# A change to a kernel

A Trainium2 kernel in raw Bass. Each change is traced through the code before it is run; then its result is given, and at the end why.

## The inputs

The reference program's inputs, by name, type and shape:

~~~text
L0_attn_x: float32 [8, 512, 128]
L0_attn_W_in: float32 [128, 1056]
L0_attn_A_log: float32 [32]
L0_attn_dt_bias: float32 [32]
L0_attn_B_norm_bias: float32 [1, 64]
L0_attn_C_norm_bias: float32 [1, 64]
L0_attn_W_out: float32 [256, 128]
L0_ffn_W_r: float32 [128, 128]
L0_ffn_W_k: float32 [128, 128]
L0_ffn_W_v: float32 [128, 128]
L0_ffn_mu_r: float32 [128]
L0_ffn_mu_k: float32 [128]
~~~

## The kernel

This version passes the check below. Parts that the changes do not touch are left out, as marked.

~~~python
from contextlib import ExitStack
import numpy as np
import concourse.bass as bass
from concourse import mybir
F32 = mybir.dt.float32
F32R = mybir.dt.float32r
I32 = mybir.dt.int32
ALU = mybir.AluOpType
ACT = mybir.ActivationFunctionType
AX_X = mybir.AxisListType.X
B, T, D = 8, 512, 128
L = 64
NC_ = T // L
NQ = B // 2
NT = NC_ * NQ
H, P, R, N = 32, 8, 2, 64
DI = H * P
G3 = R + 1
O_BC, O_Z, O_X, O_S = 0, G3 * N, G3 * N + DI, G3 * N + DI + DI * R
NS = 3 * H
WCOLS = O_S + NS
AK = 8
MAX_A = 68.0 / (0.5 * L / 2)
EPS_LN, EPS_RMS = 1e-5, 1e-6
SCALE2_INV = float(N * R)
MAGIC = 1.5 * 2.0 ** 23
TWO_PI_HI = 6.28125
TWO_PI_LO = float(2 * np.pi - 6.28125)
PI_IN = 3.1415925
MOM = 6
FLAG_AT = 6
# ... lines 32 to 47 stand in the diff
        "other": ~same,
        "late": ~same & (kl > mid),
        "early": ~same & (kl <= mid),
        "hot": (kl == m) & (m < L),
# ... lines 52 to 55 left out
def build(nc, x, w_in, a_log, dt_bias, bc_bias, w_out, w_r, w_k, w_v, mu, consts, out, force_general=False):
    ctx = ExitStack()
    with ctx:
        def sb(name, *shape, dt=F32):
            return ctx.enter_context(nc.sbuf_tensor(name, list(shape), dt))
        def sem(name):
            return ctx.enter_context(nc.semaphore(name))
# ... lines 63 to 66 left out
        def wait_past(eng, semaphore, value):
            if not isinstance(value, int) or value > 0:
                eng.wait_ge(semaphore, value)
        def steps(eng, n, body, first=1):
            for k in range(first):
                body(k)
            with eng.Fori(first, n) as k:
                body(k)
        x_all = sb("x_all", 128, NT, D)
        xnT_all = sb("xnT_all", 128, NT, 128)
        o_all = sb("o_all", 128, NT, D)
        w_sb = sb("w_sb", 128, WCOLS)
        cm = sb("cm", 128, len(CONSTS), 128)
# ... lines 80 to 85 left out
        dtb_sb = sb("dtb_sb", 128, H)
        negA = sb("negA", 128, H)
        bcb_sb = sb("bcb_sb", 128, G3 * N)
        flag = sb("flag", 128, 4)
        flag_i = sb("flag_i", 128, 1, dt=I32)
        th_all = sb("th_all", 128, NT, H)
# ... lines 92 to 98 stand in the diff
        f_all = sb("f_all", 128, NT, H)
        w2_all = sb("w2_all", 128, NT, 2, H)
        cs_all = sb("cs_all", 128, NT, 4 * H)
        ost_all = sb("ost_all", 128, NT, 6)
        ysq_all = sb("ysq_all", 128, NT, 1)
# ... lines 104 to 110 stand in the diff
        bank = [ps(n) for n in range(3)]
        scores = ctx.enter_context(nc.psum_tensor("scores", [128, R, 512], F32))
        bank += [scores[:, r, :] for r in range(R)] + [ps(n) for n in range(5, 8)]
        def c_(name):
            return cm[:, CONSTS.index(name), :]
        s_x = [sem(f"x_loaded{k}") for k in range(4)]
        s_w, s_wp = sem("w_scalars_loaded"), sem("w_in_loaded")
        s_w2 = sem("other_weights_loaded")
# ... lines 119 to 135 stand in the diff
        mdt = sb("mdt", 128, NT)
        def scratch(n):
            return o_all[:].rearrange("p t d -> p (t d)")[:, n * NT * H:(n + 1) * NT * H]\
                .rearrange("p (t h) -> p t h", h=H)
        pre3 = scratch(0)
        turns = scratch(1)
        ang = scratch(2)
# ... lines 143 to 148 stand in the diff
            return w2_all[:, bass.ds(n, 1)].rearrange("p t a h -> p (t a h)")
        def half(h):
            return slice(64 * h, 64 * h + 64)
        def carries(i):
            return not isinstance(i, int) or i < NT - NQ
        def flat(buf):
            return buf[:].rearrange("p t h -> p (t h)")
        x_hi = sb("x_hi", 128, 2, 128, dt=F32R)
        x_lo = sb("x_lo", 128, 2, 128, dt=F32R)
        w_hi = sb("w_hi", 128, O_S, dt=F32R)
        w_lo = sb("w_lo", 128, O_S, dt=F32R)
        s_split = sem("w_split")
# ... lines 161 to 163 left out
        zs = sb("zs", 128, NQ, DI)
        junk = sb("junk", 128, G3 * N)
        junk_y = sb("junk_y", 128, DI)
        msb = sb("msb", 128, 2, R)
        mse = sb("mse", 128, R)
# ... lines 169 to 175 left out
        sp = sb("sp", 128, DI)
        y = sb("y", 128, 2, DI)
        yt = sb("yt", 128, 2, 128)
        oh = sb("oh", 128, 128)
        xk = sb("xk", 128, DI * R)
        fk = sb("fk", 128, H)
        sk = sb("sk", 128, DI)
        yk = sb("yk", 128, DI)
        names = ("x_hi x_lo zbc_ps x_ps bc_ready rotated bc_turned x_silu z_silu sq_done mse_ready rb_ready w_ready "
                 "zec_ready x1_ready xg_ready t_ps t_sb sg_ps sg_ready p_ps p_added st_ready inter_ps y_ps y_ready ysq_done "
                 "yt_ps yt_sb o_ps o_sb ost_done st_zero weights").split()
        S = {n: sem(n) for n in names}
        G = {n: sem("g_" + n) for n in ("oh x1k fk_ps fk_sb s1 y_ps yk p_ps st zero own".split())}
        fst = sb("fst", 128, 2 * NQ, 6)
        fmo = sb("fmo", 128, 6, 2 * NQ)
# ... lines 191 to 207 left out
        C = {n: sem("c_" + n) for n in cnames}
        s_mix = sem("mixing_weights")
        stored = sem("stored")
        fac_v, fac_p = sem("factors_vector"), sem("factors_pool")
# ... lines 212 to 223 left out
        def moments(dve, stats, mo, n, chain, base, eps):
            n = n if isinstance(n, slice) else slice(0, n)
            even, odd = stats[:, n, 1], stats[:, n, 4]
            nc.vector.tensor_tensor(mo[:, 0, n], even, odd, ALU.add).then_inc(chain, 1)
            nc.vector.tensor_tensor(mo[:, 1, n], even, odd, ALU.subtract).then_inc(chain, 1)
            nc.vector.tensor_tensor(mo[:, 2, n], stats[:, n, 2], stats[:, n, 5], ALU.add).then_inc(chain, 1)
            dve.wait_ge(chain, base + 2)
            nc.vector.tensor_tensor(mo[:, 3, n], mo[:, 1, n], mo[:, 1, n], ALU.mult).then_inc(chain, 1)
            dve.wait_ge(chain, base + 4)
            nc.vector.scalar_tensor_tensor(out=mo[:, 4, n], in0=mo[:, 3, n], scalar=float(D // 4),
                                           in1=mo[:, 2, n], op0=ALU.mult, op1=ALU.add).then_inc(chain, 1)
            dve.wait_ge(chain, base + 5)
            nc.vector.tensor_scalar(mo[:, 5, n], mo[:, 4, n], 1.0 / D, float(eps), ALU.mult, ALU.add).then_inc(chain, 1)
        block = ctx.enter_context(nc.Block())
        @block.sync
        def _(sp_):
            for c in range(NC_):
# ... lines 241 to 255 stand in the diff
                    sp_.dma_start(
                        out.rearrange("(q h) (c l) d -> h c l q d", h=2, l=L)[h, bass.ds(c, 1)]
                        .rearrange("a l q d -> (a l) q d"),
                        o_all[64 * h:64 * h + 64, bass.ds(c * NQ, NQ)]).then_inc(stored, 16)
# ... lines 260 to 284 stand in the diff
                    pool.wait_ge(S["x_ps"], n - 1)
                    pool.wait_ge(S["zbc_ps"], n - 1)
                nc.gpsimd.tensor_tensor(x_lo[:, par], at(xnT_all, n), x_hi[:, par].bitcast(F32),
# ... lines 288 to 307 stand in the diff
                if not isinstance(n, int) or n >= 2:
                    pool.wait_ge(S["xg_ready"], n - 1)
                if isinstance(n, int) and n == 0:
                    pool.wait_ge(S["weights"], 2)
                nc.gpsimd.tensor_tensor(wx[:, par].rearrange("p a (h r) -> p (a h) r", r=R),
                                        w2_of(n).unsqueeze(2).broadcast_to([128, 2 * H, R]),
                                        rb[:, par].unsqueeze(1).broadcast_to([128, 2 * H, R]),
                                        ALU.mult).then_inc(S["w_ready"], 1)
# ... lines 316 to 328 left out
            def factors(c):
                cols = slice(c * 2 * NQ, (c + 1) * 2 * NQ)
                nc.gpsimd.tensor_tensor(tokc[:, 7, cols], tokc[:, 6, cols], halfn[:, 0:2 * NQ],
                                        ALU.pow).then_inc(fac_p, 1)
            def step(n, q, general):
                if within(n + 3) and not (isinstance(n, int) and n + 3 < 2):
                    lower_part(n + 3, (q + 3) % 2)
                if within(n + 2):
                    early(n + 2, q % 2)
                    decayed_z(n + 2, (q + 2) % NQ)
                if not general and within(n) and carries(n):
                    state(n, q)
                if isinstance(n, int) and 0 <= n - (NT - NQ) < NC_ // 2 - 1:
                    pool.wait_ge(fac_v, FAC_POW)
                    factors(n - (NT - NQ))
                if isinstance(n, int) and n == NT - 1:
                    pool.wait_ge(C["mom"], MOM)
                    rstd2(0)
            def rstd2(k):
                wait_past(pool, C["normed"], k * NQ)
                nc.gpsimd.tensor_tensor(frs[:, 0:NQ], fmo[:, 5, 0:NQ], halfn[:, 0:NQ], ALU.pow).then_inc(C["pow"], 1)
# ... lines 350 to 378 left out
            def chunk(k, par):
# ... lines 380 to 389 left out
                if isinstance(k, int) and k == 1:
                    pool.wait_ge(fac_v, 2 * FAC_POW)
# ... lines 392 to 394 left out
        def _(act):
            act.wait_ge(s_a, 32)
            nc.scalar.activation(negA[:], negA[:], ACT.Exp).then_inc(s2, 1)
            def copy_in(n, par):
                if not isinstance(n, int) or n >= 2:
# ... lines 400 to 436 stand in the diff
                nc.scalar.activation(dt, dt, ACT.Ln).then_inc(s2, 1)
            act.wait_ge(prep, FLAG_AT)
            nc.scalar.activation(halfpi[:, 1:2], halfpi[:, 0:1], ACT.Exp).then_inc(s_warm, 1)
            for j in range(2):
                act.wait_ge(p2, P_CUM[j])
                nc.scalar.activation(ec_all[:, 16 * j:16 * j + 16].rearrange("p t h -> p (t h)"), bank[4 + j][:],
                                     ACT.Exp, scale=flag[:, 0:1]).then_inc(s2, 1)
                nc.scalar.activation(eg_all[:, 16 * j:16 * j + 16].rearrange("p t h -> p (t h)"), bank[4 + j][:],
                                     ACT.Exp, scale=flag[:, 1:2]).then_inc(s2, 1)
# ... lines 446 to 453 left out
            def cos_sin(j, slots=range(4)):
                t = slice(16 * j, 16 * j + 16)
                act.wait_ge(v2, ANG_AT[j])
                for slot in slots:
                    src, scale, bias = ((turns, -1.0, halfpi[:, 0:1]), (ang_in, -1.0, 0.0), (ang_in, 1.0, 0.0),
                                        (turns, -1.0, halfpi[:, 0:1]))[slot]
                    nc.scalar.activation(cs_all[:, t, slot * H:slot * H + H], src[:, t], ACT.Sin, scale=scale,
                                         bias=bias).then_inc(s2, 1)
            cos_sin(0)
            def squares(n, par):
                act.wait_ge(S["bc_ready"], n + 1)
                if not isinstance(n, int) or n >= 2:
                    act.wait_ge(S["rb_ready"], n - 1)
                act.wait_ge(S["sq_done"], n)
                for r in range(R):
                    cols = slice(2 * r * N, (2 * r + 1) * N)
                    nc.scalar.activation(junk[:, cols], bank[0][:, cols], ACT.Square,
                                         scale=float(N) ** -0.5, accum_out=msb[:, par, r:r + 1])
                nc.scalar.activation(junk[:, N:2 * N], bank[0][:, N:2 * N], ACT.Square, scale=float(N) ** -0.5,
# ... lines 473 to 484 stand in the diff
                                     ACT.Copy).then_inc(S["t_sb"], 1)
            def late_yt(i):
                act.wait_ge(S["yt_ps"], i + 1)
                act.wait_ge(S["o_ps"], i)
                nc.scalar.activation(yt[:].rearrange("p k m -> p (k m)"), bank[6][:, 0:DI], ACT.Copy).then_inc(S["yt_sb"], 1)
# ... lines 490 to 494 left out
            def late_o(i):
                act.wait_ge(S["o_ps"], i + 1)
                nc.scalar.activation(at(o_all, i), bank[6][:, DI:DI + D], ACT.Copy).then_inc(S["o_sb"], 1)
            def step(n, q):
                if within(n - 2):
                    late_o(n - 2)
                if within(n + 1):
                    x_gate(n + 1)
                    turned(n + 1, (q + 1) % 2)
                if within(n + 3) and not (isinstance(n, int) and n + 3 < 2):
                    copy_in(n + 3, (q + 3) % 2)
                if within(n - 1):
                    late_yt(n - 1)
                if within(n + 2):
                    squares(n + 2, q % 2)
                    z_gate(n + 2, (q + 2) % NQ)
                if within(n - 1):
                    late_ysq(n - 1, (q + 1) % 2)
            act.wait_ge(S["st_zero"], 2)
            for n in range(-2, NQ):
                step(n, n % NQ)
# ... lines 516 to 567 left out
                    nc.scalar.activation(ka[:], kr[:], ACT.Square).then_inc(C["k_act"], 1)
            chunks(act, chunk)
        @block.tensor
# ... lines 571 to 592 stand in the diff
                pe.wait_ge(S["x_lo"], n + 1)
                pe.wait_ge(S["z_silu"], n)
                for k, (a, b) in enumerate(parts):
                    mm = nc.tensor.matmul(bank[0][:, 0:O_X], a[:, par], b[:, 0:O_X], start=(k == 0), stop=(k == 2))
                mm.then_inc(S["zbc_ps"], 1)
            def project_x(n, par):
                pe.wait_ge(S["x_hi"], n + 1)
                pe.wait_ge(S["x_lo"], n + 1)
                pe.wait_ge(S["xg_ready"], n)
# ... lines 602 to 609 stand in the diff
            lf = la_all[:].rearrange("p t h -> p (t h)")
            E = NQ * H
            for j in range(2):
# ... lines 613 to 620 stand in the diff
                nc.tensor.matmul(bank[2 + j][:], c_("late"), lf[:, 512 * j:512 * j + 512], start=True, stop=False)
                nc.tensor.matmul(bank[2 + j][:, 0:w], c_("early"), lf[:, 512 * j + E:512 * j + E + w], start=False,
                                 stop=True).then_inc(p2, 1)
            def angle_sums(j):
                pe.wait_ge(v2, MT_AT)
                nc.tensor.matmul(bank[6 + j][:], c_("tri"), mt[:, 512 * j:512 * j + 512], start=True, stop=False)
                pe.wait_ge(v2, PRE_AT - NC_ // 2 * (1 - j))
                nc.tensor.matmul(bank[6 + j][:], c_("ones"), pre[:, 512 * j:512 * j + 512], start=False,
                                 stop=True).then_inc(p2, 1)
# ... lines 630 to 635 stand in the diff
                for k in range(2):
                    mm = nc.tensor.transpose(bank[2][:, 128 * k:128 * k + 128],
                                             turned_bc[:, q, k:k + 2].rearrange("p g n -> p (g n)"), c_("ident"))
                mm.then_inc(S["t_ps"], 1)
# ... lines 640 to 645 stand in the diff
                                              bt[half(r), par, 1 - r, half(h)], start=True, stop=True)
                mm.then_inc(S["sg_ps"], 1)
            def rx(buf, r):
                return buf.rearrange("p (h r e) -> p r h e", r=R, e=P)[:, r]
            def new_state(r, q, x):
                for h in range(2):
                    mm = nc.tensor.matmul(bank[5][half(1 - h), 0:DI], turned_bc[half(h), q, 2 * r], rx(x, r)[half(h)],
                                          start=(r == 0), stop=(r == R - 1))
                return mm
            def from_state(par, state, stop):
                for h in range(2):
                    mm = nc.tensor.matmul(bank[7][half(h), 0:DI], bt[half(1 - h), par, h, half(h)], state[half(1 - h)],
                                          start=True, stop=stop)
                return mm
            def within_chunk(a, r, x, start, stop):
                for h in range(2):
                    mm = nc.tensor.matmul(bank[7][half(h), 0:DI], sg[half(h), a, r], rx(x, r)[half(h)], start=start,
# ... lines 663 to 690 left out
                    nc.tensor.matmul(scores[:, 1, 0:1], c_("ident"), one[:], start=True, stop=True)
# ... lines 692 to 717 left out
            def y_turn(i, par):
                pe.wait_ge(S["y_ready"], i + 1)
                pe.wait_ge(S["o_sb"], i)
                for k in range(2):
                    mm = nc.tensor.transpose(bank[6][:, k * 128:k * 128 + 128], y[:, par, k * 128:k * 128 + 128],
                                             c_("ident"))
                mm.then_inc(S["yt_ps"], 1)
            def y_out(i):
                pe.wait_ge(S["yt_sb"], i + 1)
                for k in range(2):
                    mm = nc.tensor.matmul(bank[6][:, DI:DI + D], yt[:, k], wo_sb[:, k], start=(k == 0), stop=(k == 1))
                mm.then_inc(S["o_ps"], 1)
            def step(n, general):
                q, par, other = n % NQ, n % 2, (n + 1) % 2
                if 0 < n + 1 < NT:
                    project_x(n + 1, other)
                if n + 1 < NT:
                    turn(n + 1, (n + 1) % NQ)
                if n + 2 < NT:
                    project_bc(n + 2, par)
                if within(n) and not general:
                    inter(n, q, par)
                if within(n - 1):
                    y_turn(n - 1, other)
                if within(n):
                    (mix_general if general else mix)(n, q, par)
                if n + 1 < NT:
                    score(n + 1, other)
                if within(n - 1):
                    y_out(n - 1)
            def tiles(general):
                for n in range(-1, NT + 1):
                    step(n, general)
            pe.wait_ge(s_w2, 16 * 6)
            pe.wait_ge(s_split, 2)
            pe.wait_ge(prep, FLAG_AT)
            pe.wait_ge(s2, F_AT)
# ... lines 755 to 759 left out
            def chunk(k, par):
                if has(k):
                    wait_past(pe, C["shifted"], k)
                    for q in range(NQ):
                        pe.wait_ge(C["normed"], k * NQ + q + 1)
                        mm = nc.tensor.transpose(bank[0][:, q * 128:q * 128 + 128], xn2[:, q], c_("ident"))
                    mm.then_inc(C["tr_ps"], 1)
                if has(k, 1):
                    pe.wait_ge(C["k_act"], k)
                    wait_past(pe, C["f"], (k - 1) * NQ)
                    for q in range(NQ):
                        mm = nc.tensor.matmul(bank[3][:, q * D:q * D + D], ka[:, q * 128:q * 128 + 128], wv_half[:],
# ... lines 772 to 784 left out
                for q in range(NQ):
                    nc.tensor.matmul(bank[2][:, q * D:q * D + D], cur[:, q * 128:q * 128 + 128], w_cur[:, 1],
                                     start=True, stop=False)
                    mm = nc.tensor.matmul(bank[2][:, q * D:q * D + D], prev[:, q * 128:q * 128 + 128], w_prev[:, 1],
                                          start=False, stop=True)
                mm.then_inc(C["r_ps"], 1)
# ... lines 791 to 793 left out
        def _(dve):
            vec = nc.vector
            def first_stats(k):
# ... lines 797 to 825 stand in the diff
            vec.tensor_scalar(flag[:, 0:1], flag[:, 2:3], -1.0 if force_general else MAX_A, None, ALU.is_le)\
                .then_inc(prep, 1)
# ... lines 828 to 831 left out
            vec.memset(halfpi[:, 0:1], float(np.pi / 2)).then_inc(prep, 1)
            dve.wait_ge(s_w2, 16 * 6)
            vec.tensor_scalar(one_less_mu[:], mu_sb[:], -1.0, 1.0, ALU.mult, ALU.add).then_inc(s_mix, 1)
# ... lines 835 to 841 left out
            def link(ins, value=None):
                chain[0] += 1
                ins.then_inc(v2, 1)
                assert value in (None, chain[0]), (value, chain[0])
# ... lines 846 to 859 stand in the diff
                link(vec.tensor_scalar(dt, dt, 1e-4, 0.5, ALU.max, ALU.min), CLIP_AT - 1 + j)
            for j in range(2):
                dve.wait_ge(v2, CLIP_AT - 1 + j)
                link(vec.tensor_tensor(la_all[:, tiles_of(j)], dt_all[:, tiles_of(j)],
# ... lines 864 to 870 stand in the diff
            for c in range(1, NC_):
                dve.wait_ge(v2, chain[0])
                n = link(vec.tensor_tensor(pre3[:, NQ * c:NQ * c + NQ], pre3[:, NQ * c - NQ:NQ * c],
                                           th_all[:, NQ * c - NQ:NQ * c], ALU.add))
            assert n == PRE_AT, n
            def whole_turns(j):
                cols = cols_of(j)
                tf, af = flat(turns)[:, cols], flat(ang)[:, cols]
                dve.wait_ge(p2, P_ANG[j])
# ... lines 880 to 894 left out
            def cosine_angles(j):
                af = flat(ang)[:, cols_of(j)]
                vec.scalar_tensor_tensor(out=flat(turns)[:, cols_of(j)], in0=af, scalar=-1.0, in1=af, op0=ALU.mult,
                                         op1=ALU.max).then_inc(v2, 1)
# ... lines 899 to 902 left out
            cosine_angles(0)
            chain[0] = ANG_AT[0]
# ... lines 905 to 912 stand in the diff
                vec.tensor_tensor(bc[:], bank[0][:, 0:G3 * N], bcb_sb[:], ALU.mult).then_inc(S["bc_ready"], 1)
            def rotations(n, q):
                dve.wait_ge(S["bc_ready"], n + 1)
                vec.tensor_tensor(rot[:], bc[:].rearrange("p (g a n) -> p g a n", g=G3, a=2).unsqueeze(3)
                                  .broadcast_to([128, G3, 2, 2, H]),
                                  at(cs_all, n).rearrange("p (a j n) -> p a j n", a=2, j=2).unsqueeze(1)
                                  .broadcast_to([128, G3, 2, 2, H]), ALU.mult).then_inc(S["rotated"], 1)
                dve.wait_ge(S["rotated"], n + 1)
# ... lines 921 to 950 left out
            def tokens_general(i, q, par):
# ... lines 952 to 954 left out
                def token(t):
                    n = i * L + t
                    hot = cm[:, CONSTS.index("hot"), bass.ds(t, 1) if not isinstance(t, int) else slice(t, t + 1)]
                    wait_past(dve, G["fk_ps"], n)
                    vec.tensor_scalar(oh[:], c_("other"), hot, None, ALU.mult).then_inc(G["oh"], 1)
# ... lines 960 to 975 left out
                    vec.tensor_tensor(st[:, q], bank[5][:, 0:DI], sk[:], ALU.add).then_inc(G["st"], 1)
                steps(dve, L, token, first=1 if isinstance(i, int) and i == 0 else 0)
                dve.wait_ge(G["yk"], (i + 1) * L)
            def stats(i):
                vec.bn_stats(at(ost_all, i), at(o_all, i)).then_inc(S["ost_done"], 1)
            def factor_terms(t, base):
                moments(dve, ost_all, tokc, t, fac_v, base, 0.0)
# ... lines 983 to 992 stand in the diff
                    i = k * NQ + q
                    mm = vec.scalar_tensor_tensor(out=x_all[:, i], in0=o_all[:, i], scalar=tokc[:, 7, i:i + 1],
                                                  in1=x_all[:, i], op0=ALU.mult, op1=ALU.add)
                mm.then_inc(C["x1_first"], 1)
            def stats2(k):
                for q in range(NQ):
                    vec.bn_stats(fst[:, q], at(x_all, k * NQ + q)).then_inc(C["stats"], 1)
# ... lines 1000 to 1012 left out
            def step(n, q, general):
                if within(n - 1):
                    if general:
                        tokens_general(n - 1, (q - 1) % NQ, (q + 1) % 2)
                    elif carries(n - 1):
                        state(n - 1, (q - 1) % NQ)
                    gated(n - 1, (q - 1) % NQ, (q + 1) % 2, general)
                if within(n):
                    mask(n)
                if within(n - 3):
                    dve.wait_ge(S["o_sb"], n - 2)
                    stats(n - 3)
                if isinstance(n, int) and n == NT - NQ:
                    dve.wait_ge(S["ost_done"], NT - 2 * NQ)
                    dve.wait_ge(S["ysq_done"], NT - 2 * NQ)
                    factor_terms(slice(0, NT - 2 * NQ), 0)
                if isinstance(n, int) and n == NT - 3:
                    residual(0)
                if isinstance(n, int) and n == NT - 2:
                    dve.wait_ge(C["x1_first"], 1)
                    stats2(0)
                if isinstance(n, int) and n == NT - 1:
                    dve.wait_ge(C["stats"], NQ)
                    moments(dve, fst, fmo, NQ, C["mom"], 0, EPS_LN)
                if isinstance(n, int) and n == NT:
                    norm_bias(0)
                    residual(1)
                    dve.wait_ge(C["x1_first"], 2)
                    stats2(1)
                if within(n + 1):
                    weighted_x(n + 1, (q + 1) % 2, 0)
                if within(n + 2) and not (isinstance(n, int) and n == -2):
                    biased(n + 2)
                if within(n + 1):
                    weighted_x(n + 1, (q + 1) % 2, 1)
                if within(n + 2):
                    rotations(n + 2, (q + 2) % NQ)
# ... lines 1050 to 1146 left out
~~~

## The check

Each version is built for the chip and then run in the instruction-level simulator with its race detector on. The run must end, and the outputs must be finite and agree with the reference within bounds. A version can fail by a data race, a semaphore race, a deadlock, NaN or inf, wrong values, a read of memory that it has not written, or a refusal by the build. The simulator fills memory that was never written with NaN and refuses most reads of bytes that still belong to an earlier tile. The race detector takes semaphore waits and drains, with what follows from them, as order. Queue order serves between TensorE's matmuls and transposes, except in the row-tile case below; on another engine it does not order a compute instruction's write after an earlier compute instruction's read, whatever the distance. It also counts as data races, when nothing orders them, two engines on one PSUM bank and 32-partition quadrant, reads included; two matmuls from different row tiles of one tiling mode into one bank and quadrant; and two Pool instructions in which different Q7 cores both read or both write the same 16 partitions, the cores being counted from each operand's start partition. A wait on an engine's compute instruction covers its earlier compute instructions. Most reads of SBUF or PSUM bytes last written under another tensor's name are refused, padding included.

## Change 1, to the kernel above

~~~diff
--- before.py
+++ after.py
@@ -32,16 +32,21 @@
 S_A, S_LN, S_CUM, F_AT, TABLES_AT = 1, 3, 7, 10, 19
 MIN_AT, SIG_AT, CLIP_AT, LA_AT, DTSUM_AT, MT_AT, PRE_AT = 2, 3, 5, 7, 8, 9, 17
 ANG_AT = (23, 29)
-G_AT, B_AT, WSUM_AT = 2, 5, 6
+G_AT, B_AT = 2, 4
+P_NEXT = (7, 8)
+FIRST_MOM = 5
 P_CUM, P_DECAY, P_ANG = (1, 2), (3, 5), (4, 6)
 FAC_POW = MOM + 3
-CONSTS = ["ident", "masks", "tri", "ones", "centre", "other", "late", "early", "hot"]
+CONSTS = ["ident", "centring", "shift", "edge", "masks", "tri", "ones", "centre", "other", "late", "early", "hot"]
 def constants():
     k, m = np.arange(128)[:, None], np.arange(128)[None, :]
     same, kl, ml = k // L == m // L, k % L, m % L
     mid = L // 2 - 1
     mats = {
         "ident": k == m,
+        "centring": (k == m) - 1.0 / D,
+        "shift": same & (kl == ml + 1),
+        "edge": same & (kl == 0) & (ml == L - 1),
         "masks": np.where(m < L, kl < ml, kl == ml),
         "tri": same & (kl <= ml),
         "ones": same,
@@ -92,7 +97,7 @@
         dt_all = sb("dt_all", 128, NT, H)
         g_all = sb("g_all", 128, NT, H)
         b_all = sb("b_all", 128, NT, H)
-        bnext = sb("bnext", 128, NT, H)
+        s_all = sb("s_all", 128, NT, NS)
         la_all = sb("la_all", 128, NT, H)
         ec_all = sb("ec_all", 128, NT, H)
         eg_all = sb("eg_all", 128, NT, H)
@@ -104,7 +109,9 @@
         csq_all = sb("csq_all", 128, NT, 1)
         tokc = sb("tokc", 128, 8, NT)
         halfn = sb("halfn", 128, 8)
-        epst = sb("epst", 128, 4)
+        rs_all = sb("rs_all", 128, NT)
+        eps_all = sb("eps_all", 128, NT)
+        w_s = sb("w_s", 128, NS)
         one = sb("one", 128, 1)
         def ps(n):
             return ctx.enter_context(nc.psum_tensor(f"bank{n}", [128, 512], F32))
@@ -119,17 +126,15 @@
         s_a = sem("decay_inputs_loaded")
         s_c, s_c2 = sem("identity_loaded"), sem("consts_loaded")
         s_ones = sem("fills_done")
-        s_bn = sem("next_b_shifted")
         prep = sem("prep_vector")
         bn8 = sb("bn8", 128, 2, AK, 6)
-        mo8 = sb("mo8", 128, 2, 6, AK)
-        mean8 = sb("mean8", 128, 2, AK)
-        rs8 = sb("rs8", 128, 2, AK)
-        xn8 = sb("xn8", 128, AK, D)
-        xt8 = sb("xt8", 128, AK, 128)
-        a_st, a_mo, a_me, a_rs, a_xn, a_tr, a_ev, a_mm, a_sm, a_kept, a_dt, a_exp = (sem(n) for n in (
-            "a_stats", "a_moments", "a_means", "a_rstd", "a_normed", "a_transposed", "a_evacuated", "a_projected",
-            "a_lam_theta", "a_kept", "a_dt", "a_exp"))
+        mo8 = sb("mo8", 128, 2, 5, AK)
+        a_st, a_mo, a_rs, a_tr, a_ev, a_mm, a_scaled, a_tanh, a_dt, a_exp = (sem(n) for n in (
+            "a_stats", "a_moments", "a_rstd", "a_transposed", "a_evacuated", "a_projected", "a_scaled", "a_tanh",
+            "a_dt", "a_exp"))
+        s_eps = sem("eps_scaled")
+        s_ws, s_wc = sem("w_scalars_centred"), sem("w_in_centred")
+        TURN_BANKS = (0, 1, 4, 5)
         v2, s2, p2, g2 = (sem("tables_" + n) for n in ("vector", "scalar", "tensor", "pool"))
         s_warm = sem("exp_table_loaded")
         halfpi = sb("halfpi", 128, 2)
@@ -143,6 +148,8 @@
         ang_in = scratch(3)
         def within(n):
             return not isinstance(n, int) or 0 <= n < NT
+        def of_tile(buf, n):
+            return buf[:, n:n + 1] if isinstance(n, int) else buf[:, bass.ds(n, 1)]
         def w2_of(n):
             if isinstance(n, int):
                 return w2_all[:, n].rearrange("p a h -> p (a h)")
@@ -241,15 +248,11 @@
                 for h in range(2):
                     sp_.dma_start(x_all[64 * h:64 * h + 64, NQ * c:NQ * c + NQ, :],
                                   x.rearrange("(q h) (c l) d -> h c l q d", h=2, l=L)[h, c]).then_inc(s_x[c // 2], 16)
-            sp_.dma_start(cm[:, 1:], consts[:, 128:].rearrange("p (n m) -> p n m", m=128)).then_inc(s_c2, 16)
             sp_.dma_start(w_sb[:, 0:O_S], w_in[:, 0:O_S]).then_inc(s_wp, 16)
+            sp_.dma_start(cm[:, 2:], consts[:, 256:].rearrange("p (n m) -> p n m", m=128)).then_inc(s_c2, 16)
             for dst, src in ((wo_sb[:], w_out.rearrange("(k p) n -> p k n", p=128)), (wr_sb[:], w_r), (wk_sb[:], w_k),
                              (wv_sb[:], w_v), (mu_sb[:], mu), (bcb_sb[:], bc_bias.partition_broadcast(128))):
                 sp_.dma_start(dst, src).then_inc(s_w2, 16)
-            sp_.wait_ge(g2, B_AT)
-            for h in range(2):
-                sp_.dma_start(bnext[64 * h:64 * h + L - 1], b_all[64 * h + 1:64 * h + L]).then_inc(s_bn, 16)
-                sp_.dma_start(bnext[64 * h + L - 1:64 * h + L, 0:NT - NQ], b_all[64 * h:64 * h + 1, NQ:]).then_inc(s_bn, 16)
             with sp_.Fori(0, NC_) as c:
                 sp_.wait_ge(C["outv"], (c + 1) * NQ)
                 for h in range(2):
@@ -260,25 +263,19 @@
             sp_.wait_ge(stored, 2 * 16 * NC_)
         @block.gpsimd
         def _(pool):
-            pool.dma_start(cm[:, 0], consts[:, 0:128]).then_inc(s_c, 16)
+            pool.dma_start(cm[:, 0:2], consts[:, 0:256].rearrange("p (n m) -> p n m", m=128)).then_inc(s_c, 16)
             pool.dma_start(w_sb[:, O_S:], w_in[:, O_S:]).then_inc(s_w, 16)
             pool.dma_start(negA[:], a_log.partition_broadcast(128)).then_inc(s_a, 16)
             pool.dma_start(dtb_sb[:], dt_bias.partition_broadcast(128)).then_inc(s_a, 16)
             nc.gpsimd.memset(halfn[:], -0.5).then_inc(s_ones, 1)
-            nc.gpsimd.memset(epst[:], EPS_RMS).then_inc(s_ones, 1)
             nc.gpsimd.memset(one[:], 1.0).then_inc(s_ones, 1)
             nc.gpsimd.memset(st[:], 0.0).then_inc(S["st_zero"], 1)
             nc.gpsimd.memset(curT[:, 1], 0.0).then_inc(S["st_zero"], 1)
-            pool.wait_ge(s_ones, 3)
+            pool.wait_ge(s_ones, 2)
             for k in range(NT // AK):
-                pool.wait_ge(a_mo, (k + 1) * MOM)
-                if k >= 2:
-                    pool.wait_ge(a_xn, (k - 1) * AK)
-                nc.gpsimd.tensor_tensor(rs8[:, k % 2], mo8[:, k % 2, 5, :], halfn[:, 0:AK], ALU.pow).then_inc(a_rs, 1)
-            pool.wait_ge(s_wp, 16)
-            nc.gpsimd.tensor_copy(w_hi[:], w_sb[:, 0:O_S]).then_inc(s_split, 1)
-            pool.wait_ge(s_split, 1)
-            nc.gpsimd.tensor_tensor(w_lo[:], w_sb[:, 0:O_S], w_hi[:].bitcast(F32), ALU.subtract).then_inc(s_split, 1)
+                pool.wait_ge(a_mo, (k + 1) * FIRST_MOM)
+                nc.gpsimd.tensor_tensor(rs_all[:, k * AK:k * AK + AK], eps_all[:, k * AK:k * AK + AK], halfn[:, 0:AK],
+                                        ALU.pow).then_inc(a_rs, 1)
             def lower_part(n, par):
                 pool.wait_ge(S["x_hi"], n + 1)
                 if not isinstance(n, int) or n >= 2:
@@ -288,20 +285,20 @@
                                         ALU.subtract).then_inc(S["x_lo"], 1)
             lower_part(0, 0)
             lower_part(1, 1)
+            pool.wait_ge(v2, PRE_AT)
             for j in range(2):
                 t = slice(16 * j, 16 * j + 16)
-                pool.wait_ge(v2, CLIP_AT - 1 + j)
                 nc.gpsimd.tensor_tensor(g_all[:, t], b_all[:, t], dt_all[:, t], ALU.mult).then_inc(g2, 1)
-            nc.gpsimd.memset(bnext[:, NT - NQ:], 0.0).then_inc(g2, 1)
             for j in range(2):
                 t = slice(16 * j, 16 * j + 16)
                 pool.wait_ge(g2, 1 + j)
                 nc.gpsimd.tensor_tensor(b_all[:, t], dt_all[:, t], g_all[:, t], ALU.subtract).then_inc(g2, 1)
-            pool.wait_ge(s_bn, 4 * 16)
-            nc.gpsimd.tensor_tensor(bnext[:], bnext[:], g_all[:], ALU.add).then_inc(g2, 1)
             def early(n, par):
                 pool.wait_ge(S["sq_done"], n + 1)
-                nc.gpsimd.tensor_tensor(mse[:], msb[:, par], epst[:, 0:R], ALU.add).then_inc(S["mse_ready"], 1)
+                if isinstance(n, int) and n == 0:
+                    pool.wait_ge(s_eps, 1)
+                nc.gpsimd.tensor_tensor(mse[:], msb[:, par], of_tile(eps_all, n).broadcast_to([128, R]), ALU.add)\
+                    .then_inc(S["mse_ready"], 1)
                 pool.wait_ge(S["mse_ready"], n + 1)
                 nc.gpsimd.tensor_tensor(rb[:, par], mse[:], halfn[:, 0:R], ALU.pow).then_inc(S["rb_ready"], 1)
                 pool.wait_ge(S["rb_ready"], n + 1)
@@ -400,37 +397,35 @@
                     act.wait_ge(S["x_ps"], n - 1)
                     act.wait_ge(S["zbc_ps"], n - 1)
                     act.wait_ge(S["x_lo"], n - 1)
+                if isinstance(n, int) and n < 2:
+                    act.wait_ge(a_ev, 1)
                 nc.scalar.activation(x_hi[:, par], at(xnT_all, n), ACT.Copy).then_inc(S["x_hi"], 1)
-            def lam_theta(k, j):
-                act.wait_ge(a_mm, k * 2 + j + 1)
-                ps = bank[2 + j][:, 0:4 * NS].rearrange("p (t s) -> p t s", t=4)
-                t = bass.ds(k * AK + 4 * j, 4)
-                nc.scalar.activation(b_all[:, t], ps[:, :, H:2 * H], ACT.Tanh, scale=0.5).then_inc(a_sm, 1)
-                nc.scalar.activation(th_all[:, t], ps[:, :, 2 * H:], ACT.Copy).then_inc(a_sm, 1)
+            def evacuate(n):
+                act.wait_ge(a_tr, n + 1)
+                nc.scalar.activation(xnT_all[:, 4 * n:4 * n + 4], bank[TURN_BANKS[n % 4]][:], ACT.Copy).then_inc(a_ev, 1)
+            def tanh_lam(k):
+                act.wait_ge(a_scaled, 2 * (k + 1))
+                t = slice(k * AK, k * AK + AK)
+                nc.scalar.activation(b_all[:, t], s_all[:, t, H:2 * H], ACT.Tanh, scale=0.5).then_inc(a_tanh, 1)
             def exp_dt(k):
-                act.wait_ge(a_dt, (k + 1) * 2)
-                dt = dt_all[:, bass.ds(k * AK, AK)]
+                act.wait_ge(a_dt, k + 1)
+                dt = dt_all[:, k * AK:k * AK + AK]
                 nc.scalar.activation(dt, dt, ACT.Exp).then_inc(a_exp, 1)
-            def first_phase(k):
-                for j in range(2):
-                    act.wait_ge(a_tr, k * 2 + j + 1)
-                    wait_past(act, a_mm, k * 2 + j - 1)
-                    wait_past(act, a_kept, k * 2 + j - 1)
-                    nc.scalar.activation(xt8[:, 4 * j:4 * j + 4], bank[j][:], ACT.Copy).then_inc(a_ev, 1)
-                def keep(j):
-                    act.wait_ge(a_ev, k * 2 + j + 1)
-                    nc.scalar.activation(xnT_all[:, bass.ds(k * AK + 4 * j, 4)], xt8[:, 4 * j:4 * j + 4],
-                                         ACT.Copy).then_inc(a_kept, 1)
-                keep(0)
-                keep(1)
-                if not (isinstance(k, int) and k == 0):
-                    exp_dt(k - 1)
-                lam_theta(k, 0)
-                lam_theta(k, 1)
-            steps(act, NT // AK, first_phase)
+            act.wait_ge(s_ws, 1)
+            nc.scalar.activation(w_s[:], bank[6][:, 0:NS], ACT.Copy).then_inc(s_ws, 1)
+            for n in range(2 * NT // AK):
+                evacuate(n)
+                if n in (4, 6):
+                    tanh_lam(n // 2 - 2)
+                    exp_dt(n // 2 - 2)
+            for j in range(2):
+                act.wait_ge(s_wc, j + 1)
+                nc.scalar.activation(w_hi[:, 480 * j:480 * j + 480], bank[6 + j][:, 0:480], ACT.Copy).then_inc(s_split, 1)
             copy_in(0, 0)
             copy_in(1, 1)
-            exp_dt(NT // AK - 1)
+            for k in (2, 3):
+                tanh_lam(k)
+                exp_dt(k)
             for j in range(2):
                 act.wait_ge(v2, MIN_AT - 1 + j)
                 dt = dt_all[:, 16 * j:16 * j + 16]
@@ -473,12 +468,13 @@
                                      accum_out=at(csq_all, n)).then_inc(S["sq_done"], 1)
             def x_gate(n):
                 act.wait_ge(S["x_ps"], n + 1)
-                nc.scalar.activation(bank[1][:], bank[1][:], ACT.Silu).then_inc(S["x_silu"], 1)
+                nc.scalar.activation(bank[1][:], bank[1][:], ACT.Silu, scale=of_tile(rs_all, n)).then_inc(S["x_silu"], 1)
             def z_gate(n, q):
                 act.wait_ge(S["zbc_ps"], n + 1)
                 if not isinstance(n, int) or n >= NQ:
                     act.wait_ge(S["y_ready"], n - NQ + 1)
-                nc.scalar.activation(zs[:, q], bank[0][:, O_Z:O_Z + DI], ACT.Silu).then_inc(S["z_silu"], 1)
+                nc.scalar.activation(zs[:, q], bank[0][:, O_Z:O_Z + DI], ACT.Silu, scale=of_tile(rs_all, n))\
+                    .then_inc(S["z_silu"], 1)
             def turned(n, par):
                 act.wait_ge(S["t_ps"], n + 1)
                 nc.scalar.activation(bt[:, par].rearrange("p g m -> p (g m)"), bank[2][:, 0:2 * 128],
@@ -571,22 +567,34 @@
         def _(pe):
             pe.wait_ge(s_c, 16)
             pe.wait_ge(s_w, 16)
-            def first_phase(k):
-                for j in range(2):
-                    wait_past(pe, a_ev, k * 2 + j - 1)
-                    for t in range(4 * j, 4 * j + 4):
-                        pe.wait_ge(a_xn, k * AK + t + 1)
-                        mm = nc.tensor.transpose(bank[j][:, (t % 4) * 128:(t % 4) * 128 + 128], xn8[:, t], c_("ident"))
-                    mm.then_inc(a_tr, 1)
-                for j in range(2):
-                    pe.wait_ge(a_ev, k * 2 + j + 1)
-                    wait_past(pe, a_sm, (k * 2 + j - 1) * 2)
-                    wait_past(pe, a_dt, k * 2 + j - 1)
-                    for t in range(4 * j, 4 * j + 4):
-                        mm = nc.tensor.matmul(bank[2 + j][:, (t % 4) * NS:(t % 4) * NS + NS], xt8[:, t], w_sb[:, O_S:],
-                                              start=True, stop=True)
-                    mm.then_inc(a_mm, 1)
-            steps(pe, NT // AK, first_phase)
+            nc.tensor.matmul(bank[6][:, 0:NS], c_("centring"), w_sb[:, O_S:], start=True, stop=True).then_inc(s_ws, 1)
+            def turn_x(n):
+                pe.wait_ge(s_x[n // 2], 64)
+                wait_past(pe, a_ev, n - 3)
+                for t in range(4 * n, 4 * n + 4):
+                    mm = nc.tensor.transpose(bank[TURN_BANKS[n % 4]][:, (t % 4) * 128:(t % 4) * 128 + 128], x_all[:, t],
+                                             c_("ident"))
+                mm.then_inc(a_tr, 1)
+            def project_scalars(n):
+                pe.wait_ge(a_ev, n + 1)
+                wait_past(pe, a_scaled, n - 1)
+                for t in range(4 * n, 4 * n + 4):
+                    mm = nc.tensor.matmul(bank[2 + n % 2][:, (t % 4) * NS:(t % 4) * NS + NS], xnT_all[:, t], w_s[:],
+                                          start=True, stop=True)
+                mm.then_inc(a_mm, 1)
+            def centre_w(j):
+                pe.wait_ge(s_wp, 16)
+                nc.tensor.matmul(bank[6 + j][:, 0:480], c_("centring"), w_sb[:, 480 * j:480 * j + 480], start=True,
+                                 stop=True).then_inc(s_wc, 1)
+            turn_x(0)
+            turn_x(1)
+            pe.wait_ge(s_ws, 2)
+            for n in range(2 * NT // AK):
+                if n + 2 < 2 * NT // AK:
+                    turn_x(n + 2)
+                project_scalars(n)
+            for j in range(2):
+                centre_w(j)
             parts = ((x_hi, w_hi), (x_hi, w_lo), (x_lo, w_hi))
             def project_bc(n, par):
                 pe.wait_ge(S["x_hi"], n + 1)
@@ -602,8 +610,7 @@
                 for k, (a, b) in enumerate(parts):
                     mm = nc.tensor.matmul(bank[1][:], a[:, par], b[:, O_X:O_S], start=(k == 0), stop=(k == 2))
                 mm.then_inc(S["x_ps"], 1)
-            pe.wait_ge(s_split, 2)
-            pe.wait_ge(a_ev, 2 * NT // AK)
+            pe.wait_ge(s_split, 4)
             project_x(0, 0)
             project_bc(0, 0)
             pe.wait_ge(s_c2, 16)
@@ -613,8 +620,7 @@
                 pe.wait_ge(v2, LA_AT - 1 + j)
                 nc.tensor.matmul(bank[4 + j][:], c_("centre"), lf[:, 512 * j:512 * j + 512], start=True,
                                  stop=True).then_inc(p2, 1)
-            pe.wait_ge(a_sm, 4 * NT // AK)
-            pe.wait_ge(a_dt, 2 * NT // AK)
+            pe.wait_ge(a_scaled, 2 * NT // AK)
             mt, pre = flat(th_all), flat(pre3)
             def decay_to_next(j):
                 w = 512 if j == 0 else 512 - E
@@ -630,6 +636,16 @@
             for j in range(2):
                 decay_to_next(j)
                 angle_sums(j)
+            bf, gf = flat(b_all), flat(g_all)
+            for j in range(2):
+                w = 512 if j == 0 else 512 - E
+                pe.wait_ge(g2, B_AT)
+                pe.wait_ge(s2, S_CUM)
+                nc.tensor.matmul(bank[4 + j][:], c_("shift"), bf[:, 512 * j:512 * j + 512], start=True, stop=False)
+                nc.tensor.matmul(bank[4 + j][:, 0:w], c_("edge"), bf[:, 512 * j + E:512 * j + E + w], start=False,
+                                 stop=False)
+                nc.tensor.matmul(bank[4 + j][:], c_("ident"), gf[:, 512 * j:512 * j + 512], start=False,
+                                 stop=True).then_inc(p2, 1)
             def turn(n, q):
                 pe.wait_ge(S["bc_turned"], n + 1)
                 pe.wait_ge(S["t_sb"], n)
@@ -640,6 +656,8 @@
             def score(n, par):
                 pe.wait_ge(S["t_sb"], n + 1)
                 pe.wait_ge(S["sg_ready"], n)
+                if n < 2:
+                    pe.wait_ge(S["weights"], 2 * n + 2)
                 for r in range(R):
                     for h in range(2):
                         mm = nc.tensor.matmul(scores[half(h), r, 0:L], bt[half(r), par, r, half(h)],
@@ -797,29 +815,41 @@
                 dve.wait_ge(s_x[k], 64)
                 for t in range(AK):
                     vec.bn_stats(bn8[:, k % 2, t], x_all[:, k * AK + t]).then_inc(a_st, 1)
+                st8, mo, base = bn8[:, k % 2], mo8[:, k % 2], k * FIRST_MOM
                 dve.wait_ge(a_st, (k + 1) * AK)
-                moments(dve, bn8[:, k % 2], mo8[:, k % 2], AK, a_mo, k * MOM, EPS_LN)
-                vec.tensor_scalar(mean8[:, k % 2], mo8[:, k % 2, 0, :], 0.5, None, ALU.mult).then_inc(a_me, 1)
-            def biased_dt(k):
-                for j in range(2):
-                    t = slice(k * AK + 4 * j, k * AK + 4 * j + 4)
-                    dve.wait_ge(a_sm, 2 * (k * 2 + j + 1))
-                    vec.tensor_tensor(dt_all[:, t], bank[2 + j][:, 0:4 * NS].rearrange("p (t s) -> p t s", t=4)[:, :, 0:H],
-                                      dtb_sb[:].unsqueeze(1).broadcast_to([128, 4, H]), ALU.add).then_inc(a_dt, 1)
+                vec.tensor_tensor(mo[:, 0], st8[:, :, 1], st8[:, :, 4], ALU.subtract).then_inc(a_mo, 1)
+                vec.tensor_tensor(mo[:, 1], st8[:, :, 2], st8[:, :, 5], ALU.add).then_inc(a_mo, 1)
+                dve.wait_ge(a_mo, base + 1)
+                vec.tensor_tensor(mo[:, 2], mo[:, 0], mo[:, 0], ALU.mult).then_inc(a_mo, 1)
+                dve.wait_ge(a_mo, base + 3)
+                vec.scalar_tensor_tensor(out=mo[:, 3], in0=mo[:, 2], scalar=float(D // 4), in1=mo[:, 1], op0=ALU.mult,
+                                         op1=ALU.add).then_inc(a_mo, 1)
+                dve.wait_ge(a_mo, base + 4)
+                vec.tensor_scalar(eps_all[:, k * AK:k * AK + AK], mo[:, 3], 1.0 / D, float(EPS_LN), ALU.mult, ALU.add)\
+                    .then_inc(a_mo, 1)
+            def scaled(k):
+                dve.wait_ge(a_rs, k + 1)
+                for n in (2 * k, 2 * k + 1):
+                    t = slice(4 * n, 4 * n + 4)
+                    dve.wait_ge(a_mm, n + 1)
+                    vec.tensor_tensor(s_all[:, t], bank[2 + n % 2][:, 0:4 * NS].rearrange("p (t s) -> p t s", t=4),
+                                      rs_all[:, t].unsqueeze(2).broadcast_to([128, 4, NS]), ALU.mult).then_inc(a_scaled, 1)
+                t = slice(k * AK, k * AK + AK)
+                dve.wait_ge(a_scaled, 2 * k + 2)
+                vec.tensor_tensor(dt_all[:, t], s_all[:, t, 0:H], dtb_sb[:].unsqueeze(1).broadcast_to([128, AK, H]),
+                                  ALU.add).then_inc(a_dt, 1)
             first_stats(0)
             dve.wait_ge(s_a, 32)
             for k in range(NT // AK):
                 if k + 1 < NT // AK:
                     first_stats(k + 1)
-                dve.wait_ge(a_me, k + 1)
-                dve.wait_ge(a_rs, k + 1)
-                if k >= 1:
-                    dve.wait_ge(a_tr, k * 2)
-                for t in range(AK):
-                    vec.tensor_scalar(xn8[:, t], x_all[:, k * AK + t], mean8[:, k % 2, t:t + 1], rs8[:, k % 2, t:t + 1],
-                                      ALU.subtract, ALU.mult).then_inc(a_xn, 1)
-                if k >= 1:
-                    biased_dt(k - 1)
+                if k == NT // AK - 1:
+                    for j in range(2):
+                        dve.wait_ge(s_split, j + 1)
+                        cols = slice(480 * j, 480 * j + 480)
+                        vec.tensor_tensor(w_lo[:, cols], bank[6 + j][:, 0:480], w_hi[:, cols].bitcast(F32), ALU.subtract)\
+                            .then_inc(s_split, 1)
+                scaled(k)
             dve.wait_ge(s2, S_A)
             vec.tensor_reduce(flag[:, 2:3], negA[:], AX_X, ALU.max).then_inc(prep, 1)
             dve.wait_ge(prep, 1)
@@ -846,14 +876,14 @@
                 return chain[0]
             tiles_of = lambda j: slice(16 * j, 16 * j + 16)
             for j in range(2):
-                if j == 1:
-                    biased_dt(NT // AK - 1)
                 dve.wait_ge(a_exp, 2 * j + 2)
                 dt = dt_all[:, tiles_of(j)]
                 link(vec.tensor_scalar(dt, dt, 1e9, 1.0, ALU.min, ALU.add), MIN_AT - 1 + j)
-            dve.wait_ge(a_sm, 4 * NT // AK)
+            dve.wait_ge(a_tanh, NT // AK)
             link(vec.tensor_scalar(b_all[:], b_all[:], 0.5, 0.5, ALU.mult, ALU.add), SIG_AT)
             dve.wait_ge(v2, SIG_AT)
+            dve.wait_ge(a_rs, NT // AK)
+            vec.tensor_scalar(eps_all[:], eps_all[:], EPS_RMS, None, ALU.mult).then_inc(s_eps, 1)
             for j in range(2):
                 dve.wait_ge(s2, S_LN - 1 + j)
                 dt = dt_all[:, tiles_of(j)]
@@ -864,7 +894,7 @@
                                        negA[:].unsqueeze(1).broadcast_to([128, 16, H]), ALU.mult), LA_AT - 1 + j)
             link(vec.tensor_reduce(mdt[:], dt_all[:], AX_X, ALU.add))
             dve.wait_ge(v2, LA_AT + 1)
-            link(vec.scalar_tensor_tensor(out=th_all[:], in0=th_all[:], scalar=1.0 / H,
+            link(vec.scalar_tensor_tensor(out=th_all[:], in0=s_all[:, :, 2 * H:], scalar=1.0 / H,
                                           in1=mdt[:].unsqueeze(2).broadcast_to([128, NT, H]), op0=ALU.mult,
                                           op1=ALU.mult), MT_AT)
             link(vec.memset(pre3[:, 0:NQ], 0.0))
@@ -905,8 +935,9 @@
             def token_weights(j):
                 t = tiles_of(j)
                 dve.wait_ge(s2, S_CUM)
-                dve.wait_ge(g2, WSUM_AT)
-                vec.tensor_tensor(w2_all[:, t, 0], bnext[:, t], eg_all[:, t], ALU.mult).then_inc(S["weights"], 1)
+                dve.wait_ge(p2, P_NEXT[j])
+                vec.tensor_tensor(w2_all[:, t, 0], bank[4 + j][:].rearrange("p (t h) -> p t h", h=H), eg_all[:, t],
+                                  ALU.mult).then_inc(S["weights"], 1)
                 vec.tensor_tensor(w2_all[:, t, 1], g_all[:, t], eg_all[:, t], ALU.mult).then_inc(S["weights"], 1)
             def biased(n):
                 dve.wait_ge(S["zbc_ps"], n + 1)
@@ -983,10 +1014,10 @@
                 dve.wait_ge(fac_v, base + MOM)
                 vec.scalar_tensor_tensor(out=tokc[:, 1, t], in0=ysq_all[:, t, 0], scalar=EPS_LN, in1=tokc[:, 5, t],
                                          op0=ALU.mult, op1=ALU.add).then_inc(fac_v, 1)
-                vec.tensor_scalar(tokc[:, 2, t], csq_all[:, t, 0], EPS_RMS, EPS_LN * EPS_RMS * SCALE2_INV, ALU.add,
-                                  ALU.mult).then_inc(fac_v, 1)
+                vec.tensor_tensor(tokc[:, 2, t], csq_all[:, t, 0], eps_all[:, t], ALU.add).then_inc(fac_v, 1)
                 dve.wait_ge(fac_v, base + MOM + 2)
-                vec.tensor_tensor(tokc[:, 6, t], tokc[:, 1, t], tokc[:, 2, t], ALU.add).then_inc(fac_v, 1)
+                vec.scalar_tensor_tensor(out=tokc[:, 6, t], in0=tokc[:, 2, t], scalar=EPS_LN * EPS_RMS * SCALE2_INV,
+                                         in1=tokc[:, 1, t], op0=ALU.mult, op1=ALU.add).then_inc(fac_v, 1)
             def residual(k):
                 dve.wait_ge(fac_p, k // 2 + 1)
                 for q in range(NQ):
~~~

### Trace

1. Hunks in order.
- Constants: `B_AT` 4, `P_NEXT`, `FIRST_MOM` 5, and matrices centring, shift and edge. Buffers: `bnext`, `epst`, `xn8`, `xt8` and others go; `s_all`, `rs_all`, `eps_all`, `w_s` come. Semaphores `a_scaled`, `a_tanh`, `s_eps`, `s_ws`, `s_wc` are new.
- Sync: `cm` is split 0:2 / 2:, and the `bnext` DMAs go.
- Pool: rstd goes to `rs_all`, the weight split is removed, g/b come after `PRE_AT`, and `early` uses `eps_all`.
- ACT: `evacuate`, `tanh_lam`, `exp_dt`, and `w_hi` from banks 6 and 7. The gates take `scale=of_tile(rs_all, n)`.
- PE: `w_s` centring (bank 6), `turn_x` (banks 0, 1, 4, 5), `project_scalars` (banks 2, 3), `centre_w` (banks 6, 7), a wait on `s_split` 4, next-b sums in banks 4 and 5, and a weights wait in `score`.
- DVE: new moments, `scaled`, `w_lo` from banks 6 and 7, `s_eps`, theta from `s_all`, weights from bank 4+j, and factor terms with `eps_all`.

2. Constants and loads. `cm[:, 0:2]` takes consts columns 0:256, and `cm[:, 2:]` the rest. PE waits `s_c` 16 and `s_w` 16 before the centring matmul, so ident, centring and `w_sb[:, O_S:]` are written. Shift and edge are used after `s_c2` 16.

3. `s_ws`. PE increments to 1, ACT waits 1, copies `w_s` and increments to 2, and PE waits 2. The second increment follows the first, so each value has one meaning.

4. Does `turn_x` overwrite a bank still being read? n = 4 uses bank 0 and waits `a_ev` 1, which is `evacuate(0)`. n = 7 uses bank 5 and waits `a_ev` 4, which is `evacuate(3)`. The x load wait is 64 = 2 chunks x 2 halves x 16. This closes on `wait_past(pe, a_ev, n - 3)`.

5. `project_scalars(n)` reads `xnT_all` after `a_ev` n+1. Bank 2 at n = 2 waits `a_scaled` 1, the read of n = 0. At n = 7 it waits 6. `scaled(k)` waits `a_mm` n+1 for its own bank and `a_rs` k+1 for its rstd.

6. Can the four engines hang? ACT at n = 4 waits `a_scaled` 2, from DVE `scaled(0)`, which needs `a_mm` 2 and so `evacuate(1)`, already done. At n = 6 it needs `a_scaled` 4, which needs `a_mm` 4, i.e. evacuations 0 to 3. DVE at k = 3 waits `s_split` before `scaled(3)`. The route to it: PE's n = 7 needs `a_scaled` 6, given by `scaled(2)`, which precedes the wait. Then `centre_w` runs, and ACT copies `w_hi` before `tanh_lam(2)`. No cycle appears.

7. First moments: five increments per k. The mult waits base+1, the stt base+3 and the last base+4, so each input is covered. Pool waits (k+1)*5 before `pow`. `bn8` and `mo8` are reused at k+2 by DVE itself; `scaled(k)` waits `a_rs` k+1, which Pool gives after that k's full moment count.

8. `s_split` now has two writers. ACT has:
`nc.scalar.activation(w_hi[:, 480 * j:480 * j + 480], bank[6 + j][:, 0:480], ACT.Copy).then_inc(s_split, 1)`
DVE has `dve.wait_ge(s_split, j + 1)`, then a `w_lo` subtraction with `.then_inc(s_split, 1)`.
At j = 0 DVE waits for 1. DVE has incremented nothing yet, so only ACT's first copy can supply it. This one is sound.

9. At j = 1 DVE waits for 2. The intended pair is ACT's copies 0 and 1. After ACT copy 0 gives 1, DVE's own `w_lo` half 0 can give the second increment. ACT copy 1 has only `act.wait_ge(s_wc, 2)` in front of it, and no line orders it against DVE's first subtraction. So value 2 is reachable as {ACT0, ACT1} or as {ACT0, DVE0}.

10. Does another line put ACT1 ahead of DVE1? `scaled(2)`, before it on DVE, waits `a_mm` 6 and `a_rs` 3, both earlier than `centre_w`. DVE does not wait on `s_wc`. After the loop come other waits, but too late. With the second pair, DVE reads `w_hi[:, 480:960]` while ACT may be writing it, and reads bank 7 while ACT may be reading it. The Trainium skill's PSUM page counts two engines reading one bank and quadrant together as a collision too, so the consequence is real and not just bookkeeping.

11. Does duration save it? ACT copy 1 follows copy 0 directly and could finish before DVE0. That makes values possibly right in one run, but the wait's identity stays ambiguous. PE's `pe.wait_ge(s_split, 4)` needs all four increments and is sound.

12. Later banks. After `s_split` 4, PE may write banks 0, 1, 4 and 5, since ACT's copies follow its evacuations. Next-b sums wait `s2` 7, after both cumulative exps read banks 4 and 5. `p2` reaches 7 and 8 as `P_NEXT`. `score(0)` into the scores banks waits `weights` 2, after DVE has read bank 4; `score(1)` waits 4. Bank 5's first state write lies in left-out lines.

13. Pool's g and b wait `PRE_AT` 17, and the DVE links count 2, 3, 5, 7, 8, 9, 10, 17, which agrees. `B_AT` is 4 increments of `g2`. The edge width for j = 1 is 512 − 128 = 384, reading to column 1024 exactly. `early(0)` waits `s_eps` after the in-place scaling, which waits `a_rs` 4.

14. Numbers. Gates scale by rstd. The BC part stays unscaled, and its epsilon is multiplied by variance plus `EPS_LN`, so the normalisation is unchanged. `tokc` row 2 and row 6 keep the same scale on both terms. No value fault is seen.

15. Weighing. The one fault is the DVE wait for 2 on `s_split`, which concurrent increments from ACT and DVE can meet. The ambiguity exists on every schedule. The data and bank conflicts on half 1 follow from it and are read as its consequence. The forecast is a report of a semaphore race, with a data race as the nearest alternative.

Verdict before the run: it fails with a semaphore race (chance of passing: 5 in 100).

### Result

The version failed with a semaphore race.

~~~text
SemaphoreRace: DVE (I-5784) waits for semaphore $130 w_split >= 2, which can be met by DVE (I-5782) (incremented it to 2) and also by Activation (I-887) (incremented it to 3): on hardware the wait may pass after either.
~~~

## Trying a fix

Steps 8 to 10 found it: on `w_split` ($130), DVE I-5784 is the wait for 2, I-5782 the first `w_lo` subtraction and Activation I-887 the second `w_hi` copy. Both copies must be counted before DVE increments; waiting for 2 ahead of the loop needs no new semaphore.

~~~diff
--- before.py
+++ after.py
@@ -845,6 +845,6 @@
                     first_stats(k + 1)
                 if k == NT // AK - 1:
+                    dve.wait_ge(s_split, 2)
                     for j in range(2):
-                        dve.wait_ge(s_split, j + 1)
                         cols = slice(480 * j, 480 * j + 480)
                         vec.tensor_tensor(w_lo[:, cols], bank[6 + j][:, 0:480], w_hi[:, cols].bitcast(F32), ALU.subtract)\
~~~

Before the hoisted wait DVE has added nothing to `s_split`, so only ACT's two copies can make 2, and both subtractions follow both copies. The total stays 4 for PE. No cycle arises: ACT's second copy needs only `s_wc` 2, which PE gives without `scaled(3)`. The remaining risk is a hidden fault, such as the first write to bank 5 against DVE's weights read, whose waits are left out. Chance of passing: 84 in 100.

The patched version passed the check.

The run confirms that no race or hang is left under this check; the patched version was not run on a chip. The patch cures the fault, but gives up the overlap of DVE's first subtraction with ACT's second copy. "Both copies must be counted before DVE increments" is too strong: a semaphore of ACT's own would also do. "needs only `s_wc` 2" leaves out ACT's work ahead of it, among it the evacuations, and `tanh_lam` and `exp_dt` for 0 and 1. None of it waits for `scaled(3)`. The bank 5 risk rested on left-out lines.

## Why change 1 failed

A wait for a count proves an event only if no increment unordered with it can take that event's place. An increment that the wait did not count is safe when it is ordered after the wait or after the increments that were counted. In the run the wait counted ACT's first copy and DVE's first subtraction, and ACT's second copy was ordered neither after the wait nor after that subtraction.

In the kernel before the change both `s_split` increments were Pool's, the second behind `pool.wait_ge(s_split, 1)`.

A chip could be harmed too. An early pass lets DVE read `w_hi[:, 480:960]` before or during ACT's write. It also lets DVE read bank 7 while ACT reads it, which the Trainium skill's PSUM page measures as a collision with wrong data. That harm itself is not run.

The trace in hindsight. The forecast before the first run was right. Step 9 decided it, naming the pair {ACT0, DVE0} against {ACT0, ACT1}, and step 10 excluded other ordering lines. Step 11 left open whether ACT's second copy would finish before DVE's first subtraction; in the run DVE's increment came first. Step 12 left bank 5's first state write to left-out lines. The patched version passed with those lines and PE's waits unchanged, so the check found no fault there.

To carry over. When a change makes a second engine increment a semaphore that it also waits on, list every set of increments that can reach each waited value. If the waiter's own increment can stand in for one of the other engine's, the wait does not prove that the other engine has got that far.
